# A change to a kernel

A Trainium2 kernel in raw Bass. Each change is traced through the code before it is run; then its result is given, and at the end why.

## The inputs

The reference program's inputs, by name, type and shape:

~~~text
x: float32 [6250, 128]
src: int32 [106250]
dst: int32 [106250]
edge_attr_64: float32 [106250, 64]
edge_weight: float32 [106250]
L0_gnn_We1: float32 [64, 128]
L0_gnn_be1: float32 [128]
L0_gnn_We2: float32 [128, 128]
L0_gnn_be2: float32 [128]
L0_gnn_Wt: float32 [1, 128]
L0_gnn_bt: float32 [128]
L0_gnn_Wn1: float32 [256, 128]
L0_gnn_bn1: float32 [128]
L0_gnn_Wn2: float32 [128, 128]
L0_gnn_bn2: float32 [128]
~~~

## The kernel

This version passes the check below. Parts that the changes do not touch are left out, as marked.

~~~python
from contextlib import ExitStack
import concourse.bass as bass
from concourse import mybir
ALU = mybir.AluOpType
ACT = mybir.ActivationFunctionType
AX_X = mybir.AxisListType.X
# ... lines 7 to 12 stand in the diff
SP_ENGINE = mybir.EngineType.SP
P = 128
TILES = 4
GE = TILES * P
SG = 4
SE = SG * GE
W = 64
EPS = 1e-5
NEWTON = 3
NEWTON_START = 0x5f375a86
RSTD_STEPS = 3 + 3 * NEWTON
ROOT_BY = 8.0 / 3.0
BT = 4
XCH = 2
RING = 4
PAIR = 2
PE2 = PAIR * GE
EF_LAG, MSG_LAG, H_LAG, SUM_LAG, ADD_LAG, SUPER_LAG = 1, 2, 3, 3, 4, 6
RAW, RAW_BEFORE = 8, 4
ORDER = [0, 2, 1, 3]
SRC_AT = 7
W1, IDS = W + 1, 13
# ... lines 35 to 43 stand in the diff
    E, F = edge_attr.shape
    SUPERS = 1 + E // SE
    G = SUPERS * SG
    SHARED = SUPERS * SE - E
    PAIRS = G // PAIR
    BODY = 4
    SLOTS = PAIR * BODY
    TURNS = SUPERS // 2
    FIRST_TURN = -(-(SPARE.stop + MSG_LAG) // BODY)
    SPAN_TABLES = 4
    SUFFIX_STEPS = next(n for n in range(16) if 1 << n >= SUPERS)
    STEPS = PAIRS + SUPER_LAG - 1
    ROWS = [P, G - P]
    BN = BT * P
    FULL = N // BN
    LAST = N - FULL * BN
    BLOCKS = [(P, BT)] * FULL + [(LAST, 1)]
    CHUNKS = FULL // XCH
    JOBS = BLOCKS + [(P, BT)] * RAW_BEFORE
    ZERO = -(-(N + W) // len(BLOCKS))
# ... lines 64 to 66 left out
    table = nc.dram_tensor("node_table", (N, C), F32).ap()
    spans_dram = nc.dram_tensor("spans_dram", (G, 2), I32).ap()
    with ExitStack() as ctx:
# ... lines 70 to 73 left out
        def sem(name):
            return ctx.enter_context(nc.semaphore(name))
# ... lines 76 to 82 left out
        be1_c, be2_c, wt_c, bt_c = (sb(n, [P, 1]) for n in ("be1_c", "be2_c", "wt_c", "bt_c"))
# ... lines 84 to 88 left out
        acc = sb("acc", [P, 2, N + W])
# ... lines 90 to 92 left out
        src_rows = sb("src_rows", [P, 2, GE], I32)
        dst_rows = sb("dst_rows", [P, 2, GE], I32)
# ... lines 95 to 98 left out
        dst_e = sb("dst_e", [P, G, TILES])
        dst_more = sb("dst_more", [P, TILES])
        spans = sb("spans", [1, G, 2], I32)
        widths = sb("widths", [1, G])
        widest = sb("widest", [1, SUPERS], I32)
        widest_all = sb("widest_all", [1, 1], I32)
        least_from = sb("least_from", [1, 2, 2 * SUPERS])
        lowest = sb("lowest", [1, SUPERS], I32)
        ea = [sb(f"ea{i}", [P, SG, TILES * F]) for i in range(2)]
        ew = [sb(f"ew{i}", [P, SG, GE]) for i in range(2)]
        eaT = sb("eaT", [P, 2, PAIR * 2 * P])
        h1 = sb("h1", [P, 2, PE2])
# ... lines 111 to 116 stand in the diff
        onehot = sb("onehot", [P, 2, PAIR * TILES, W1])
        onehot_more = sb("onehot_more", [P, TILES, W])
        found = sb("found", [P, BODY, PAIR, 2, W])
        hits_more = sb("hits_more", [P, W])
        ids_f = h[:, 0:4, :].rearrange("p (a b) e -> p a b e", a=2)
        table_sb = ([h1[:, b // 2, b % 2 * GE:(b % 2 + 1) * GE] for b in range(RING)] + [tw[:, 0, 0:GE]]
                    + [gathered[:, b, :] for b in range(SLOTS)])
        raw_rows = ([h[:, SLOTS - RAW_BEFORE + g, :] for g in range(RAW_BEFORE)]
                    + [raw_own[:, g, :] for g in range(RAW - RAW_BEFORE)])
        raw_pairs = [h[:, 4:6, :], h[:, 6:8, :], raw_own[:, 0:2, :], raw_own[:, 2:4, :]]
        xT = efw[:, :, :].rearrange("p a (b t n) -> p (a b) t n", b=2, t=BT)
        staged_sums, staged_counts = staged_own[:, 0, :], staged_own[:, 1, :]
        y_rows = staged_own[:, 2, :].rearrange("p (t c) -> p t c", c=C)
        psH = psum("psH", [P, 2, GE])
# ... lines 131 to 141 left out
        end_banks = [psT[:, 0:C], psE[:, 1, 0:C], psH[:, 0, 0:C], psH[:, 1, 0:C]]
        ids_banks = [[psH[:, 0, :], psH[:, 1, :]], [psM[:, 0, :], psM[:, 1, :]]]
        raw_bank = psS[:, :]
        raw_xT = onehot[:, 1, :, :].rearrange("p t w -> p (t w)")[:, 0:GE]
        wn1_in, weights_in, late_in, src_in, dst_in = (
            sem(n) for n in ("wn1_in", "weights_in", "late_in", "src_in", "dst_in"))
        x_in = [sem(f"x_in{i}") for i in range(CHUNKS + 1)]
        table_out = [sem(f"table_out{i}") for i in range(3)]
        span_out, spans_in = sem("span_out"), sem("spans_in")
        ea_in = [sem(f"ea_in{i}") for i in range(BODY)]
        ew_in = [sem(f"ew_in{i}") for i in range(BODY)]
        raw_e_in = [sem(f"raw_e_in{i}") for i in range(3)]
        raw_in = [sem(f"raw_in{i}") for i in range(RAW)]
        gather_in = [[sem(f"gather_in{i}_{part}") for part in range(2)] for i in range(BODY)]
# ... lines 156 to 161 stand in the diff
        ident_ready, zero_ready, window_ids_ready, tables_zero = (
            sem(n) for n in ("ident_ready", "zero_ready", "window_ids_ready", "tables_zero"))
        xT_ps, xT_ready, table_ps, table_ready = (sem(n) for n in ("xT_ps", "xT_ready", "table_ps", "table_ready"))
        raw_xT_ps, raw_xT_ready, raw_ps, raw_ready = (
            sem(n) for n in ("raw_xT_ps", "raw_xT_ready", "raw_ps", "raw_ready"))
        src_cast, dst_cast, dst_moved = sem("src_cast"), sem("dst_cast"), sem("dst_moved")
        dst_shifted = sem("dst_shifted")
        src_ps, dst_ps, src_e_ready, dst_e_ready = (
            sem(n) for n in ("src_ps", "dst_ps", "src_e_ready", "dst_e_ready"))
        span_found, span_ready, spans_ready = (sem(n) for n in ("span_found", "span_ready", "spans_ready"))
        eaT_ps, eaT_ready, h1_ps, h1_ready, tw_ready = (
            sem(n) for n in ("eaT_ps", "eaT_ready", "h1_ps", "h1_ready", "tw_ready"))
        ef_ps, efw_ready, msg_ps, pre_ready, h_ready = (
            sem(n) for n in ("ef_ps", "efw_ready", "msg_ps", "pre_ready", "h_ready"))
        onehot_ready, hits_ready, last_counted = (sem(n) for n in ("onehot_ready", "hits_ready", "last_counted"))
        sum_ps, sums_ready, acc_added, y_copied = (
            sem(n) for n in ("sum_ps", "sums_ready", "acc_added", "y_copied"))
        last_pre, last_h = sem("last_pre"), sem("last_h")
        more_first, more_onehot, more_moved, more_hits, more_counted, more_sum, more_added = (
            sem(n) for n in ("more_first", "more_onehot", "more_moved", "more_hits", "more_counted", "more_sum",
                             "more_added"))
        staged, lowest_step, mean_var_ready = sem("staged"), sem("lowest_step"), sem("mean_var_ready")
        end_ps, end_y = sem("end_ps"), sem("end_y")
        end_staged, end_root, end_step = sem("end_staged"), sem("end_root"), sem("end_step")
        mean_var = sb("mean_var", [P, BT + 1, 2])
        var, half, rstd, shift = (sb(n, [P, BT + 1]) for n in ("var", "half", "rstd", "shift"))
        bits = sb("bits", [P, BT + 1], I32)
        class Room:
            def __init__(self, name, rows, n, at, free, bank, sums, counts, y, x_at):
# ... lines 191 to 193 left out
                self.y_ps, self.y_ready, self.stats_ready, self.moments_ready = (
                    sem(f"{name}_{what}") for what in ("y_ps", "y_ready", "stats_ready", "moments_ready"))
                self.rstd_step, self.shift_ready, self.y_done = (
                    sem(f"{name}_{what}") for what in ("rstd_step", "shift_ready", "y_done"))
# ... lines 198 to 200 left out
        full = Room("full", P, BT, at=slice(0, BT), free=1, bank=psM[:, 0, :], sums=staged_sums, counts=staged_counts, y=y_rows,
                    x_at=lambda b, t, n: x_sb[:, bass.ds(b, 1), t * C:(t + n) * C]
                    .rearrange("p a (t c) -> p (a t) c", c=C))
        last = Room("last", LAST, 1, at=slice(BT, BT + 1), free=0, bank=psE[:, 0, :], sums=sums[:, FULL * BN:N], counts=counts[:, FULL * BN:N],
                    y=tiled(x_sb[0:LAST, FULL, 0:C]), x_at=lambda b, t, n: tiled(x_sb[0:LAST, FULL, t * C:(t + n) * C]))
        block = ctx.enter_context(nc.Block())
        def by_block(a):
            return a[0:FULL * BN].rearrange("(b p t) c -> p b (t c)", p=P, t=BT), a[FULL * BN:N]
        x_blocks, x_last = by_block(x)
        out_blocks, out_last = by_block(out)
        table_blocks, table_last = by_block(table)
        def wait(eng, semaphore, value):
            if not (isinstance(value, int) and value <= 0):
# ... lines 214 to 217 left out
        def live(i, k, lag):
            return not isinstance(i, int) or 0 <= i * BODY + k - lag < PAIRS
        def upto(n):
            return min(n, PAIRS) if isinstance(n, int) else n
        def super_at(i, k):
            return i * 2 + (k - SUPER_LAG) // 2
        def super_live(i, k):
            return k % 2 == 0 and (not isinstance(i, int) or 0 <= super_at(i, k) < SUPERS)
# ... lines 226 to 235 left out
        def main_loop(eng, engine, step, finish, end, held):
            checked[engine] = False
# ... lines 238 to 242 left out
            most = nc.values_load(widest_all[0:1, 0:1], engines=(engine,), min_val=0, max_val=N - 1)
# ... lines 244 to 249 left out
            with eng.Else():
                checked[engine] = True
# ... lines 252 to 273 left out
        def lowest_of(engine, i):
            return nc.values_load(lowest[0:1, bass.ds(i * 2 - 2, 1)], engines=(engine,), min_val=0, max_val=N - 1)
        def finish_one(eng, blocks, low, work, last):
            b = eng.snap(blocks, min_val=0, max_val=FULL)
            with eng.If(low - b * BN >= BN):
                work(eng.snap(blocks, min_val=0, max_val=FULL - 1))
                if last:
                    eng.reg_add(blocks, blocks, 1)
        def widest_of(engine, m):
            return nc.values_load(widest[0:1, bass.ds(m, 1)], engines=(engine,), min_val=0, max_val=N - 1)
        def span_of(engine, g):
            return (nc.values_load(spans[0:1, bass.ds(g, 1), 0], engines=(engine,), min_val=0, max_val=N - 1),
                    nc.values_load(spans[0:1, bass.ds(g, 1), 1], engines=(engine,), min_val=0, max_val=N - 1))
        def least_of(engine, g):
            return nc.values_load_multi_w_load_instructions(
                spans[0:1, bass.ds(g, PAIR), 0], engines=(engine,), min_val=0, max_val=N - 1,
# ... lines 290 to 299 stand in the diff
            at = (p if p < SPARE.start else p - len(SPARE)) % BODY * PAIR
            return gathered[:, at:at + PAIR, :]
        def landing(p, part):
            if p in SPARE:
                return spare_in[p - SPARE.start][part], 16 * PART[part]
            n = p if p < SPARE.start else p - len(SPARE)
            return gather_in[n % BODY][part], n // BODY * (16 * PART[part])
        def added_for(p):
            if p >= CLOSE_FROM:
                return p - 1
            if p in SPARE:
                return RAW_BEFORE // PAIR + p - SPARE.start + 1
# ... lines 312 to 316 left out
        col, row = "(c a) -> c a", "(a c) -> a c"
        loads_first = [(wn1[:, :, :], Wn1.rearrange("(a k) c -> k a c", k=P)),
                       (bn1_all[:, :], bn1.rearrange(row, a=1).to_broadcast([P, C]))]
        loads_act = [(we1[0:F, :], We1), (we1[F:2 * F, :], We1), (be1_c[:, :], be1.rearrange(col, a=1)),
# ... lines 321 to 323 left out
        loads_late = [(wn2[:, :], Wn2), (bn2_all[:, :], bn2.rearrange(row, a=1).to_broadcast([P, C]))]
        N_WEIGHTS = len(loads_act) + len(loads_sp)
        @block.sync
        def _(sp):
            def load_x(c):
                sp.dma_start(x_sb[:, c * XCH:(c + 1) * XCH, :],
                             x_blocks[:, c * XCH:(c + 1) * XCH, :]).then_inc(x_in[c], 16)
            def load_rows(tile, a, landed):
                last, first, second = by_group(a)
                for to, of in ((tile[0:SG, 0, :], last), (tile[SG:P, 0, :], first), (tile[0:ROWS[1], 1, :], second)):
                    sp.dma_start(to, of).then_inc(landed, 16)
            def edges_of(n):
                return (E - SE if n < 2 else (n // 2 - 1) * SE) + n % 2 * PE2
            def load_edges(n):
                of = edge_attr[bass.ds(edges_of(n), PE2), :]
                to = ea[n // 2 % 2][:, n % 2 * PAIR:(n % 2 + 1) * PAIR, :]
                if n < RAW // PAIR:
                    sp.dma_start(to, of.rearrange("(g p j) f -> p g (j f)", p=P, j=TILES)).then_inc(ea_in[n % BODY], 16)
                else:
                    sp.dma_start(to.rearrange("p g (j f) -> p (g j) f", j=TILES),
                                 of.rearrange("(t p) f -> p t f", p=P)).then_inc(ea_in[n % BODY], 16)
            def load_weights_of(n):
                sp.dma_start(ew[n // 2 % 2][:, n % 2 * PAIR:(n % 2 + 1) * PAIR, :].rearrange("p g e -> p (g e)"),
                             edge_weight[bass.ds(edges_of(n), PE2)].rearrange("(a e) -> a e", a=1).to_broadcast([P, PE2]))\
                    .then_inc(ew_in[n % BODY], 16)
            def load_raw_e(n, a, b):
                part = src[E - SE:E] if a < SG else src[0:SE]
                sp.dma_start(raw_e[:, a:b, :], part.rearrange("(g p j) -> p g j", p=P, j=TILES)
                             [:, a % SG:(b - 1) % SG + 1, :]).then_inc(raw_e_in[n], 16)
            load_raw_e(0, 0, 2)
            for c in range(CHUNKS):
# ... lines 355 to 357 left out
                if c == 3:
                    load_raw_e(2, 4, 8)
                    load_rows(src_rows, src, src_in)
            sp.dma_start(x_sb[0:LAST, FULL, 0:C], x_last).then_inc(x_in[CHUNKS], 16)
            load_rows(dst_rows, dst, dst_in)
            for to, of in loads_sp:
                sp.dma_start(to, of).then_inc(weights_in, 16)
            for b, (rows, n) in enumerate(BLOCKS):
                sp.wait_ge(table_ready, b + 1)
                sp.dma_start(table_blocks[:, b, :] if b < FULL else table_last,
# ... lines 368 to 371 left out
            load_weights_of(0)
            load_weights_of(1)
            sp.wait_ge(span_ready, 2)
            for r in range(2):
                sp.dma_start(spans_dram[r * P:r * P + ROWS[r], :], span_i[0:ROWS[r], r, :]).then_inc(span_out, 16)
            load_edges(2)
            load_edges(3)
            sp.wait_ge(span_out, 32)
            sp.dma_start(spans[:, :, :], spans_dram.rearrange("(a g) k -> a g k", a=1)).then_inc(spans_in, 16)
            for to, of in loads_late:
                sp.dma_start(to, of).then_inc(late_in, 16)
# ... lines 383 to 405 stand in the diff
            sp.wait_ge(last.y_done, 1)
            sp.dma_start(out_last, x_sb[0:LAST, FULL, 0:C]).then_inc(y_out, 16)
        @block.gpsimd
        def _(pool):
            pool.memset(ident[:, :], 0.0).then_inc(ident_ready, 1)
            pool.wait_ge(ident_ready, 1)
            pool.affine_select(out=ident[:, :], in_=ident[:, :], compare_op=ALU.not_equal, fill=1.0,
                               base=0, pattern=[[-1, P]], channel_multiplier=1).then_inc(ident_ready, 1)
            pool.iota(window_ids[:, :], pattern=[[1, W]], base=0, channel_multiplier=0,
                      allow_small_or_imprecise_dtypes=True).then_inc(window_ids_ready, 1)
            pool.iota(split_ids[:, :, :], pattern=[[IDS, W1 // IDS], [1, IDS + 1]], base=0, channel_multiplier=0,
# ... lines 417 to 419 left out
            def gather_rows(to, rows, index, landed, by=16):
                pool.indirect_dma_start(to, None, rows, bass.IndirectOffsetOnAxis(index, 0)).then_inc(landed, by)
            for g in range(RAW):
                if g % 2 == 0 and g <= SG:
                    pool.wait_ge(raw_e_in[g // 2], 16)
                for t in range(TILES):
                    gather_rows(raw_rows[g][:, t * C:(t + 1) * C], x, raw_e[:, g, ORDER[t]:ORDER[t] + 1], raw_in[g])
            pool.wait_ge(src_e_ready, 2)
            wait_table(pool)
            for p in range(RAW // PAIR, PAIRS):
# ... lines 430 to 432 left out
                for q in range(PAIR):
                    for t in range(TILES):
                        if p in FETCHED + ACT_FETCHED and q * TILES + t == PAIR * TILES - 1:
                            continue
# ... lines 437 to 440 left out
                        gather_rows(rows_of(p)[:, q, t * C:(t + 1) * C], table,
                                    src_e[:, p * PAIR + q, t:t + 1], landed,
                                    32 if p in FETCHED + ACT_FETCHED and q * TILES + t == PAIR * TILES - 2 else 16)
        @block.scalar
        def _(act):
            for to, of in loads_first:
                act.dma_start(to, of).then_inc(wn1_in, 16)
            for to, of in loads_act:
                act.dma_start(to, of).then_inc(weights_in, 16)
            act.wait_ge(zero_ready, 2)
            nc.scalar.activation(shift[:, 0:1], zero_c[:, :], ACT.Sigmoid).then_inc(full.y_done, 1)
            def zero_counts(b):
                at = slice(b * ZERO, min(N + W, (b + 1) * ZERO))
# ... lines 454 to 469 left out
            def place_rows(p):
                act.wait_ge(pre_ready, p - (BODY - 1))
                to = rows_of(p)[:, PAIR - 1, (TILES - 1) * C:TILES * C]
                if p in FETCHED:
                    f = FETCHED.index(p)
                    act.wait_ge(rows_in[f % 2], (f // 2 + 1) * (16 * P))
                    nc.scalar.activation(to, fetched[:, f % 2, :], ACT.Copy).then_inc(placed, 1)
                else:
                    f = ACT_FETCHED.index(p)
                    act.wait_ge(act_rows_in[f % 2], (f // 2 + 1) * (16 * P))
                    nc.scalar.activation(to, act_fetched[:, f % 2, :], ACT.Copy).then_inc(act_placed, 1)
            def fetch_rows(s):
                f, at = divmod(s - ACT_FROM, ACT_STEPS)
# ... lines 483 to 489 stand in the diff
                parts = range(at * ACT_ROWS, min((at + 1) * ACT_ROWS, P))
                rows = numbers_of(ACT_ENGINE, ACT_FETCHED[f], parts)
                for part, row in zip(parts, rows):
                    act.dma_start(act_fetched[part:part + 1, f % 2, :], table[bass.ds(row, 1), :])\
                        .then_inc(act_rows_in[f % 2], 16)
            def relu(at):
                return nc.scalar.activation(at, at, ACT.Relu)
            def last_step(at):
                copy_sums(PAIRS - 2, PAIRS - 2)
                act.wait_ge(last_pre, 1)
                relu(h[:, at, :]).then_inc(last_h, 1)
# ... lines 501 to 506 left out
            def step(i, k):
# ... lines 508 to 510 left out
                        last_step((PAIRS - 1) % BODY * PAIR)
                    return
                if live(i, k, ADD_LAG):
                    copy_sums(s - ADD_LAG, k - ADD_LAG)
                if TILE < k <= TILE + BT // 2 and 1 <= i < TURNS:
                    finish_one(act, blocks, low["now"], lambda b: copy_tiles((k - TILE - 1) * 2), False)
                if live(i, k, H_LAG):
                    g = s - H_LAG
                    at = g % BODY * PAIR
                    act.wait_ge(pre_ready, g + 1)
                    relu(h[:, at:at + PAIR, :].rearrange("p q e -> p (q e)")).then_inc(h_ready, 1)
                if s - 1 in FETCHED + ACT_FETCHED:
# ... lines 523 to 528 stand in the diff
                if s == 0:
                    act.wait_ge(table_out[0], 16 * RING)
                    relu_h1(s)
                if s == 1:
                    act.wait_ge(table_out[1], 16 * RING)
                if live(i, k, 0):
                    if s < BODY:
                        for n in ([], [0], [1], [2, 3])[s]:
                            weigh(n)
# ... lines 538 to 544 stand in the diff
            def weigh(s):
                act.wait_ge(ew_in[s % BODY], s // BODY * 16 + 16)
                wait(act, efw_ready, s - 1)
                of = ew[s // 2 % 2][:, s % 2 * PAIR:(s % 2 + 1) * PAIR, :]
                to = tw[:, s % 2, :]
                if s < RAW // PAIR:
                    to = to.rearrange("c (o q i p) -> c q o i p", o=2, q=PAIR, i=2)
                    of = of.rearrange("c q (p i o) -> c q o i p", i=2, o=2)
                    parts = [(to[:, q, :, :, :], of[:, q, :, :, :]) for q in range(PAIR)]
                else:
                    parts = [(to.rearrange("c (o m p) -> c o m p", o=2, p=P),
                              of.rearrange("c q (i o p) -> c o (q i) p", i=2, o=2))]
                for to, of in parts:
                    made = nc.scalar.activation(to, of, ACT.Sigmoid, bias=bt_c[:, :], scale=wt_c[:, :])
                made.then_inc(tw_ready, 1)
            def relu_h1(s):
                act.wait_ge(h1_ps, s + 1)
                nc.scalar.activation(h1[:, s % 2, :], psH[:, :, :].rearrange("p r e -> p (r e)"), ACT.Relu,
                                     bias=be1_c[:, :]).then_inc(h1_ready, 1)
# ... lines 564 to 576 left out
            def store_block(b):
                act.wait_ge(full.y_done, b * BT + (BT + full.free))
                act.dma_start(out_blocks[:, bass.ds(b, 1), :], x_sb[:, bass.ds(b, 1), :]).then_inc(y_out, 16)
            def stage(b):
                for to, of in ((staged_counts, counts), (staged_sums, sums)):
                    nc.scalar.activation(to.rearrange("c (t p) -> c t p", t=BT),
                                         of[:, bass.ds(b * BN, BN)].rearrange("c (p t) -> c t p", t=BT), ACT.Copy)\
                        .then_inc(staged, 1)
            def stage_half(b):
                nc.scalar.activation(staged_sums.rearrange("c (t p) -> c t p", t=BT)[:, BT // 2:BT, :],
                                     sums[:, bass.ds(b * BN, BN)].rearrange("c (p t) -> c t p", t=BT)[:, BT // 2:BT, :],
# ... lines 588 to 599 left out
            b = act.snap(blocks, min_val=0, max_val=FULL)
            with act.If(b < FULL):
                b = act.snap(blocks, min_val=0, max_val=FULL - 1)
# ... lines 603 to 607 left out
                nc.scalar.activation(half[:, :], mean_var[:, :, 1], ACT.Sqrt, bias=eps_c[:, :],
# ... lines 609 to 616 left out
        def _(pe):
            def transpose_ids(a, b):
                rows = ids_f[0:ROWS[b], a, b, :].rearrange("g (j p) -> g j p", j=TILES)
                for q, j in enumerate(ORDER):
                    mm = nc.tensor.transpose(ids_banks[a][b][:, q * P:q * P + ROWS[b]], rows[:, j, :],
                                             ident[0:ROWS[b], 0:ROWS[b]])
                if a == 1 and b == 0:
                    rows = ids_f[0:RAW, a, b, :].rearrange("g (p j) -> g j p", j=TILES)
                    for q, j in enumerate(ORDER):
# ... lines 626 to 628 left out
            def transpose_x(b):
# ... lines 630 to 635 left out
                of = x_sb[0:rows, b, :] if b < len(BLOCKS) else raw_rows[b - len(BLOCKS)]
                for q in range(n):
                    mm = nc.tensor.transpose(xT_banks[b % 2][:, q * P:q * P + rows],
                                             of[:, q * C:(q + 1) * C], ident[0:rows, 0:rows])
# ... lines 640 to 668 left out
            def more_windows(m, s, k, wide):
                with pe.If(wide >= W):
                    wait(pe, efw_ready, upto(s - EF_LAG))
                    if isinstance(m, int) and m == SUPERS - 1:
# ... lines 673 to 675 left out
                    for q in range(SG):
                        lo, hi = span_of(PE_ENGINE, m * SG + q)
                        with pe.If(hi - lo >= W):
                            with pe.Fori(lo + W, hi + 1, W):
                                pe.reg_add(windows, windows, 1)
                                n = pe.snap(windows, min_val=1)
# ... lines 682 to 691 left out
            def node_tiles(b, t):
# ... lines 693 to 695 left out
                for q in range(2):
                    mm = multiply_tile(P, full, slice((t + q) * P, (t + q + 1) * P), y_ps[:, q * C:(q + 1) * C])
# ... lines 698 to 703 left out
            def step(i, k):
# ... lines 705 to 707 left out
                raw = isinstance(i, int) and i == 0
                if k == TILE and not (isinstance(i, int) and not 1 <= i < TURNS):
                    low["now"] = lowest_of(PE_ENGINE, i)
                if raw and k == 3:
                    raw_product(3)
                    pe.wait_ge(late_in, 32)
                if live(i, k, 0):
# ... lines 715 to 721 left out
                if raw and k < 3:
                    raw_transposes(k)
                if raw and k == 0:
# ... lines 725 to 728 left out
                late_sums = isinstance(i, int) and s in (SUM_LAG, PAIRS + 1)
                if not late_sums:
                    sums_step(i, k, s)
                if live(i, k, MSG_LAG):
                    g = s - MSG_LAG
                    if isinstance(i, int) and g == PAIRS - 1:
                        pe.wait_ge(pre_ready, PAIRS - 1)
                    if raw and k == MSG_LAG:
                        pe.wait_ge(dst_e_ready, 2)
                    pe.wait_ge(efw_ready, g + 1)
                    for q in range(PAIR):
                        for t in range(TILES):
                            at = t // 2 * (PAIR * 2) + q * 2 + t % 2
                            of = slice(at * P, (at + 1) * P)
                            mm = nc.tensor.matmul(psM[:, q, t * P:(t + 1) * P], efw[:, (k - MSG_LAG) % 2, of],
                                                  wn1[:, 1, :], start=True, stop=True)
                    mm.then_inc(msg_ps, 1)
                if raw and k == SUM_LAG:
                    pe.wait_ge(raw_ready, RAW - RAW_BEFORE)
                if late_sums:
                    sums_step(i, k, s)
# ... lines 750 to 755 stand in the diff
                        mm = nc.tensor.matmul(psH[:, a, :], we1[a * F:(a + 1) * F, :],
                                              eaT[a * F:(a + 1) * F, k % 2, :], start=True, stop=True)
                    mm.then_inc(h1_ps, 1)
                if raw and k in (0, 2):
                    raw_product(k)
                if live(i, k, EF_LAG):
# ... lines 762 to 769 stand in the diff
                    mm.then_inc(ef_ps, 1)
                if raw and k == 1:
                    raw_product(1)
                if raw and k == 2:
                    raw_transposes(3)
            def sums_step(i, k, s):
                if live(i, k, SUM_LAG) and not (isinstance(i, int) and s - SUM_LAG == PAIRS - 1):
                    pe.wait_ge(h_ready, s - SUM_LAG + 1)
                if TILE <= k < TILE + BT // 2 and not (isinstance(i, int) and not 1 <= i < TURNS):
                    finish_one(pe, blocks, low["now"], lambda b: node_tiles(b, (k - TILE) * 2), k > TILE)
                if live(i, k, SUM_LAG):
                    g = s - SUM_LAG
                    if isinstance(i, int) and g == PAIRS - 1:
# ... lines 783 to 797 left out
            def multiply_counts():
                pe.wait_ge(last_counted, 2 * PAIR)
                nc.tensor.matmul(last.bank[0:LAST, 0:C], counts[:, FULL * BN:N], bn2_all[:, :], start=True, stop=False)
                b = pe.snap(blocks, min_val=0, max_val=FULL)
                with pe.If(b < FULL):
                    b = pe.snap(blocks, min_val=0, max_val=FULL - 1)
# ... lines 804 to 808 left out
            def follow_gathers(s, part):
                p = s - MSG_LAG
                if isinstance(p, int) and RAW // PAIR <= p < PAIRS - 1:
                    landed, count = landing(p, part)
# ... lines 813 to 828 left out
            def finish_all(b):
                pe.wait_ge(staged, b * 2 + 2)
                pe.nop(nofuse=True)
                for q in range(BT):
                    at = slice(q * P, (q + 1) * P)
                    mm = multiply_tile(P, full, at, full.bank[:, at])
                mm.then_inc(full.y_ps, 1)
            def end():
# ... lines 837 to 840 left out
                nc.tensor.matmul(last.bank[0:LAST, 0:C], sums[:, FULL * BN:N], wn2[:, :], start=False, stop=True)\
                    .then_inc(last.y_ps, 1)
                b = pe.snap(blocks, min_val=0, max_val=FULL)
                with pe.If(b < FULL):
                    b = pe.snap(blocks, min_val=0, max_val=FULL - 1)
# ... lines 846 to 858 left out
        def _(dve):
            def cast(a, rows, b, done):
                nc.vector.tensor_copy(ids_f[0:ROWS[b], a, b, :], rows[0:ROWS[b], b, :]).then_inc(done, 1)
            def spread(ids, a, b, ready):
                nc.vector.tensor_copy(ids[:, b * P:b * P + ROWS[b], :].rearrange("p g q -> p q g"),
                                      ids_banks[a][b].rearrange("p (q g) -> p q g", q=TILES)[:, :, 0:ROWS[b]])\
                    .then_inc(ready, 1)
            def find_spans(b):
                for n, op in enumerate((ALU.min, ALU.max)):
                    nc.vector.tensor_reduce(span_f[0:ROWS[b], b, n:n + 1], ids_f[0:ROWS[b], 1, b, :], AX_X, op)\
                        .then_inc(span_found, 1)
            def move_ids(b):
                nc.vector.tensor_scalar(ids_f[0:ROWS[b], 1, b, :], ids_f[0:ROWS[b], 1, b, :],
                                        span_f[0:ROWS[b], b, 0:1], None, ALU.subtract).then_inc(dst_shifted, 1)
            def add_bias(to, bank):
                rows, n = to.shape[0], to.shape[1] // C
                return nc.vector.tensor_tensor(
                    tiled(to), tiled(bank[0:rows, 0:n * C]),
                    bn1_all[0:rows, :].rearrange("p (a c) -> p a c", a=1).to_broadcast([rows, n, C]), ALU.add)
# ... lines 878 to 882 left out
            def find_lowest():
# ... lines 884 to 886 left out
                nc.vector.memset(least_from[:, :, :], float(N)).then_inc(lowest_step, 1)
# ... lines 888 to 902 left out
            def ids_part(b):
                if b == 5:
                    dve.wait_ge(src_in, 48)
                    for r in range(2):
                        cast(0, src_rows, r, src_cast)
# ... lines 908 to 910 left out
                if b == 10:
                    dve.wait_ge(dst_in, 48)
                    for r in range(2):
                        cast(1, dst_rows, r, dst_cast)
# ... lines 915 to 917 left out
                if b == 14:
                    dve.wait_ge(span_found, 4)
                    for r in range(2):
                        nc.vector.tensor_copy(span_i[0:ROWS[r], r, :], span_f[0:ROWS[r], r, :]).then_inc(span_ready, 1)
# ... lines 922 to 937 left out
            def dst_of(g):
                return dst_e[:, bass.ds(g, 1), :].rearrange("p a t -> p (a t)")
# ... lines 940 to 944 left out
            def add_tiles(to, hot):
                return nc.vector.tensor_reduce(to, hot.rearrange("p t w -> p w t"), AX_X, ALU.add)
            def add_at(to, lo, what):
                at = to[:, bass.ds(lo, W)]
                return nc.vector.tensor_tensor(at, at, what, ALU.add)
            def add_found(lo, place, q):
                at = acc[:, :, bass.ds(lo, W)]
                return nc.vector.tensor_tensor(at, at, found[:, place, q, :, :], ALU.add)
            def more_windows(m, s, wide):
                with dve.If(wide >= W):
                    dve.wait_ge(acc_added, upto(s - ADD_LAG) * PAIR)
                    if isinstance(s, int) and s > PAIRS + 1:
                        dve.wait_ge(last_counted, 2 * PAIR)
                    for q in range(SG):
                        lo, hi = span_of(DVE_ENGINE, m * SG + q)
                        with dve.If(hi - lo >= W):
                            dve.reg_add(wide_groups, wide_groups, 1)
                            nc.vector.tensor_scalar(dst_more[:, :], dst_of(m * SG + q), -float(W), None, ALU.add)\
                                .then_inc(more_first, 1)
                            dve.wait_ge(more_first, dve.snap(wide_groups, min_val=1))
                            dve.nop(nofuse=True)
                            with dve.Fori(lo + W, hi + 1, W) as at:
                                dve.reg_add(windows, windows, 1)
                                n = dve.snap(windows, min_val=1)
                                find_hits(onehot_more[:, :, :], dst_more[:, :]).then_inc(more_onehot, 1)
                                dve.wait_ge(more_onehot, n)
                                nc.vector.tensor_scalar(dst_more[:, :], dst_more[:, :], -float(W), None, ALU.add)\
# ... lines 972 to 981 left out
            def make_pre(to, of, rows):
                return nc.vector.tensor_tensor(to, of, rows, ALU.add)
# ... lines 984 to 988 left out
                        split_ids[:, :, 0:IDS], dst[:, t:t + 1], None, ALU.is_equal)
                made.then_inc(onehot_ready, 1)
            def hits(g, k):
                dve.wait_ge(onehot_ready, (g + 1) * PAIR)
                nc.vector.tensor_reduce(
                    found[:, (k - MSG_LAG) % BODY, :, 1, :],
                    onehot[:, (k - MSG_LAG) % 2, :, 0:W].rearrange("p (q t) w -> p q w t", q=PAIR), AX_X, ALU.add)\
                    .then_inc(hits_ready, 1)
            def second_layer(g, k):
                dve.wait_ge(ef_ps, g + 1)
                nc.vector.scalar_tensor_tensor(efw[:, (k - EF_LAG) % 2, :],
# ... lines 1000 to 1005 stand in the diff
                dve.wait_ge(msg_ps, g + 1)
                if isinstance(g, int) and g < RAW // PAIR:
                    rows = raw_pairs[g]
                    if g < RAW_BEFORE // PAIR:
                        dve.wait_ge(table_ready, len(BLOCKS) + (g + 1) * PAIR)
                    else:
                        dve.wait_ge(raw_ready, (g + 1) * PAIR - RAW_BEFORE)
                else:
                    slot = (place - len(SPARE)) % BODY * PAIR
                    rows = rows_of(g) if isinstance(g, int) else gathered[:, slot:slot + PAIR, :]
                    for part in range(2):
                        landed, count = (landing(g, part) if isinstance(g, int)
                                         else (gather_in[slot // PAIR][part], (i - 1) * (16 * PART[part])))
                        dve.wait_ge(landed, count)
                make_pre(h[:, at, :], psM[:, :, :], rows).then_inc(pre_ready, 1)
            def step(i, k):
                s = i * BODY + k
                if isinstance(i, int) and s == RAW - RAW_BEFORE - 1:
                    add_raw_bias(s)
                if checked[DVE_ENGINE] and super_live(i, k):
                    more_windows(super_at(i, k), s, widest_of(DVE_ENGINE, super_at(i, k)))
                    if isinstance(i, int) and super_at(i, k) == SUPERS - 1:
                        stage_first_counts()
                if isinstance(i, int) and s > PAIRS:
                    last_step(s)
                    return
                if live(i, k, ADD_LAG):
# ... lines 1033 to 1037 left out
                if live(i, k, MSG_LAG):
                    g = s - MSG_LAG
                    if isinstance(g, int) and g == 0:
                        dve.wait_ge(dst_e_ready, 2)
                    hot(g, k, 0)
                if live(i, k, ADD_LAG):
# ... lines 1044 to 1046 left out
                if live(i, k, MSG_LAG):
                    hot(s - MSG_LAG, k, 1)
                    hits(s - MSG_LAG, k)
                if isinstance(i, int) and s == PAIRS:
                    dve.wait_ge(sum_ps, PAIRS - 2)
                    for q in range(PAIR):
                        hot(PAIRS - 1, k + 1, q)
                    hits(PAIRS - 1, k + 1)
                    for n in range(PAIRS - 3, PAIRS):
                        last_lows[n] = least_of(DVE_ENGINE, n * PAIR)
                    second_layer(PAIRS - 1, k)
                    pre(PAIRS - 2, i, k)
                    return
                if isinstance(i, int) and s == 0:
                    for r in range(2):
# ... lines 1062 to 1067 stand in the diff
                    add_raw_bias(2)
                if live(i, k, EF_LAG):
                    if isinstance(i, int) and s < ADD_LAG:
                        dve.wait_ge(tw_ready, s - EF_LAG + 1)
                    second_layer(s - EF_LAG, k)
                if isinstance(i, int) and s == 1:
                    add_raw_bias(1)
                    find_lowest()
                if k < BODY - 1 and live(i, k + 1, ADD_LAG):
                    ahead[k + 1] = least_of(DVE_ENGINE, (s + 1 - ADD_LAG) * PAIR)
            last_lows = {}
            def last_step(s):
# ... lines 1080 to 1111 left out
            def add_sums(g, q, of):
                dve.wait_ge(acc_added, g * PAIR + q)
                add_at(sums, last_lows[g][q], of).then_inc(acc_added, 1)
            def pre_tile(at, t):
                of = slice(t * C, (t + 1) * C)
                dve.wait_ge(last_gather_in[1 + t], 16)
                make_pre(h[:, at, of], psM[:, 1, of], rows_of(PAIRS - 1)[:, 1, of]).then_inc(last_pre, 1)
# ... lines 1119 to 1122 left out
            def stage_one(b, to, of):
                nc.vector.tensor_copy(to.rearrange("c (t p) -> c t p", t=BT),
                                      of[:, bass.ds(b * BN, BN)].rearrange("c (p t) -> c t p", t=BT))\
# ... lines 1126 to 1129 left out
            def stage_first_counts():
                b = dve.snap(blocks, min_val=0, max_val=FULL)
                with dve.If(b < FULL):
                    dve.wait_ge(last_counted, 2 * PAIR)
                    dve.nop(nofuse=True)
                    stage_one(dve.snap(blocks, min_val=0, max_val=FULL - 1), staged_counts, counts)
            def make_y(room, b, n, product):
                nc.vector.scalar_tensor_tensor(room.y, room.x_at(b, 0, n), 2.0, product,
                                               ALU.mult, ALU.add).then_inc(room.y_ready, 1)
# ... lines 1139 to 1149 left out
            def start_scale(room, b, at):
                nc.vector.tensor_scalar(var[0:room.rows, at], mean_var[0:room.rows, at, 1], EPS, None, ALU.add)\
# ... lines 1152 to 1156 left out
                nc.vector.tensor_scalar(rstd[0:room.rows, at].bitcast(I32), bits[0:room.rows, at], -1.0,
                                        float(NEWTON_START), ALU.mult, ALU.add).then_inc(room.rstd_step, 1)
            def newton(room, b, at, n):
                before = b * RSTD_STEPS + (3 + 3 * n)
                to, own, x = half[0:room.rows, at], rstd[0:room.rows, at], var[0:room.rows, at]
# ... lines 1162 to 1166 left out
                nc.vector.scalar_tensor_tensor(own, to, 1.5, own, ALU.add, ALU.mult).then_inc(room.rstd_step, 1)
# ... lines 1168 to 1176 left out
            def end_scale(b):
                nc.vector.tensor_scalar(var[:, :], mean_var[:, :, 1], EPS, None, ALU.add).then_inc(end_step, 1)
                dve.wait_ge(end_root, 1)
                nc.vector.reciprocal(rstd[:, :], half[:, :]).then_inc(end_step, 1)
                dve.wait_ge(end_step, 2)
                nc.vector.scalar_tensor_tensor(half[:, :], rstd[:, :], ROOT_BY * ROOT_BY, var[:, :], ALU.mult, ALU.mult)\
                    .then_inc(end_step, 1)
                dve.wait_ge(end_step, 3)
                nc.vector.tensor_tensor(half[:, :], half[:, :], rstd[:, :], ALU.mult).then_inc(end_step, 1)
                dve.wait_ge(end_step, 4)
                nc.vector.scalar_tensor_tensor(half[:, :], half[:, :], -10.0 / 3.0, half[:, :], ALU.add, ALU.mult)\
                    .then_inc(end_step, 1)
                dve.wait_ge(end_step, 5)
                nc.vector.scalar_tensor_tensor(rstd[:, :], half[:, :], 5.0, rstd[:, :], ALU.add, ALU.mult)\
                    .then_inc(full.rstd_step, RSTD_STEPS)
                find_shift(full, b, slice(0, BT + 1))
            def make_row(room, b, t):
                nc.vector.tensor_scalar(room.x_at(b, t, 1), room.y[:, t:t + 1, :],
                                        rstd[0:room.rows, room.at][:, t:t + 1], shift[0:room.rows, room.at][:, t:t + 1],
                                        ALU.mult, ALU.add).then_inc(room.y_done, 1)
# ... lines 1197 to 1204 left out
            def finish(i, k):
                if k == SCALE and not (isinstance(i, int) and not 2 <= i <= TURNS):
                    finish_one(dve, blocks, lowest_of(DVE_ENGINE, i - 1), block_scale, True)
                if k == STAGE and not (isinstance(i, int) and not 1 <= i < TURNS):
                    low["now"] = lowest_of(DVE_ENGINE, i)
                if k == Y and not (isinstance(i, int) and not 1 <= i < TURNS):
# ... lines 1211 to 1215 left out
            def end_tile(b, t):
                return nc.vector.scalar_tensor_tensor(full.y[:, t:t + 1, :], full.x_at(b, t, 1), 2.0,
                                                      tiled(end_banks[t]), ALU.mult, ALU.add)
# ... lines 1219 to 1227 left out
            def end():
                dve.wait_ge(acc_added, G)
                b = dve.snap(blocks, min_val=0, max_val=FULL)
                with dve.If(b < FULL):
                    b = dve.snap(blocks, min_val=0, max_val=FULL - 1)
                    nc.vector.tensor_copy(
                        staged_sums.rearrange("c (t p) -> c t p", t=BT)[:, 0:BT // 2, :],
                        sums[:, bass.ds(b * BN, BN)].rearrange("c (p t) -> c t p", t=BT)[:, 0:BT // 2, :])\
# ... lines 1236 to 1273 left out
def kernel(**inputs):
# ... lines 1275 to 1280 left out
    for name in _INS:
        a = _np.ascontiguousarray(inputs[name])
# ... lines 1283 to 1289 left out
~~~

## The check

Each version is built for the chip and then run in the instruction-level simulator with its race detector on. The run must end, and the outputs must be finite and agree with the reference within bounds. A version can fail by a data race, a semaphore race, a deadlock, NaN or inf, wrong values, a read of memory that it has not written, or a refusal by the build. The simulator fills memory that was never written with NaN and refuses most reads of bytes that still belong to an earlier tile.

## Change 1, to the kernel above

~~~diff
--- before.py
+++ after.py
@@ -7,6 +7,7 @@
 F32 = mybir.dt.float32
 BF16 = mybir.dt.bfloat16
 I32 = mybir.dt.int32
+I16 = mybir.dt.int16
 DVE_ENGINE = mybir.EngineType.DVE
 PE_ENGINE = mybir.EngineType.PE
 ACT_ENGINE = mybir.EngineType.Activation
@@ -35,9 +36,10 @@
 PART = (6, PAIR * TILES - 6)
 CLOSE_FROM = 20
 SPARE = range(8, 10)
-FETCH_ROWS, FETCH_STEPS = 13, 10
-FETCHED = list(range(17, 98, FETCH_STEPS))
-ACT_ROWS, ACT_STEPS, ACT_FROM = 8, 16, 6
+FETCH_ROWS, FETCH_FROM, FETCH_TILES = 14, 11, 10
+FETCHED = [FETCH_FROM + (-(-(f + 1) * P // FETCH_ROWS)) - 4 for f in range(FETCH_TILES)]
+PACK_AT, HALF = 4, 1 << 16
+ACT_ROWS, ACT_STEPS, ACT_FROM = 10, 13, 6
 ACT_FETCHED = list(range(ACT_FROM + ACT_STEPS, 103, ACT_STEPS))
 def gnn_kernel(nc, x, src, dst, edge_attr, edge_weight, We1, be1, We2, be2, Wt, bt, Wn1, bn1, Wn2, bn2, out):
     N, C = x.shape
@@ -111,6 +113,7 @@
         tw = sb("tw", [P, 2, PE2])
         efw = sb("efw", [P, 2, PE2])
         gathered = sb("gathered", [P, SLOTS, GE])
+        packed = dst_rows[:, :, 2 * C:2 * C + P // 2]
         act_fetched = dst_rows[:, 0, 0:2 * C].bitcast(F32).rearrange("p (a c) -> p a c", c=C)
         fetched = sb("fetched", [P, 2, C])
         h = sb("h", [P, SLOTS, GE])
@@ -156,6 +159,7 @@
         spare_in = [[sem(f"spare_in{i}_{part}") for part in range(2)] for i in SPARE]
         rows_in = [sem(f"rows_in{i}") for i in range(2)]
         placed, act_placed = sem("placed"), sem("act_placed")
+        rows_packed = sem("rows_packed")
         act_rows_in = [sem(f"act_rows_in{i}") for i in range(2)]
         last_gather_in = [sem(f"last_gather_in{i}") for i in range(1 + TILES)]
         y_out = sem("y_out")
@@ -290,10 +294,15 @@
                 skip_runtime_bounds_check_because="the least of the group's nodes, which the inputs bound")[1]
         def numbers_of(engine, p, parts):
             g = p * PAIR + PAIR - 1
-            return nc.values_load_multi_w_load_instructions(
-                src_rows[g % P:g % P + 1, g // P, :].rearrange("a (j p) -> a j p", j=TILES)
-                [:, ORDER[TILES - 1], parts.start:parts.stop], engines=(engine,), min_val=0, max_val=N - 1,
-                skip_runtime_bounds_check_because="the edge's source node, which the inputs bound")[1]
+            words = nc.values_load_multi_w_load_instructions(
+                packed[g % P:g % P + 1, g // P, parts.start // 2:parts.stop // 2], engines=(engine,),
+                min_val=0, max_val=(N - 1) * (HALF + 1),
+                skip_runtime_bounds_check_because="two numbers of the edges' source nodes, which the inputs bound")[1]
+            for word in words:
+                second = word // HALF
+                for row in (word - second * HALF, second):
+                    yield nc.s_assert_within(row, 0, N - 1,
+                                             skip_runtime_bounds_check_because="half of a word, a source node's number")
         def rows_of(p):
             if p in SPARE:
                 return raw_own[:, (p - SPARE.start) * PAIR:(p - SPARE.start + 1) * PAIR, :]
@@ -383,23 +392,22 @@
             load_weights_of(2)
             load_weights_of(3)
             def fetch_rows(n):
-                f, at = divmod(n - (FETCHED[0] - FETCH_STEPS + 4), FETCH_STEPS)
-                if not 0 <= f < len(FETCHED) or at * FETCH_ROWS >= P:
-                    return
-                if f == 0 and at == 0:
+                first = (n - FETCH_FROM) * FETCH_ROWS
+                if n == FETCH_FROM:
+                    sp.wait_ge(rows_packed, 2)
                     wait_table(sp)
-                if at == 0 and f > 1:
-                    sp.wait_ge(placed, f - 1)
-                parts = range(at * FETCH_ROWS, min((at + 1) * FETCH_ROWS, P))
-                rows = numbers_of(SP_ENGINE, FETCHED[f], parts)
-                for part, row in zip(parts, rows):
-                    sp.dma_start(fetched[part:part + 1, f % 2, :], table[bass.ds(row, 1), :])\
-                        .then_inc(rows_in[f % 2], 16)
+                for f in range(FETCH_TILES):
+                    parts = range(max(first - f * P, 0), min(first + FETCH_ROWS - f * P, P))
+                    if n < FETCH_FROM or not parts:
+                        continue
+                    if parts.start == 0 and f > 1:
+                        sp.wait_ge(placed, f - 1)
+                    for part, row in zip(parts, numbers_of(SP_ENGINE, FETCHED[f], parts)):
+                        sp.dma_start(fetched[part:part + 1, f % 2, :], table[bass.ds(row, 1), :])\
+                            .then_inc(rows_in[f % 2], 16)
             for n in range(BODY, PAIRS):
                 sp.wait_ge(eaT_ps, n - BODY + 1)
                 load_edges(n)
-                if n == BODY:
-                    sp.wait_ge(src_in, 48)
                 fetch_rows(n)
                 sp.wait_ge(tw_ready, n - BODY + 1)
                 load_weights_of(n)
@@ -483,7 +491,7 @@
                 if not 0 <= f < len(ACT_FETCHED) or at * ACT_ROWS >= P:
                     return
                 if f == 0 and at == 0:
-                    act.wait_ge(src_in, 48)
+                    act.wait_ge(rows_packed, 2)
                     wait_table(act)
                 if at == 0 and f > 1:
                     act.wait_ge(act_placed, f - 1)
@@ -523,6 +531,8 @@
                     place_rows(s - 1)
                 if live(i, k, 0):
                     act.wait_ge(eaT_ps, s + 1)
+                    if s > BODY:
+                        act.wait_ge(h1_ps, s - 1)
                     nc.scalar.activation(eaT[:, k % 2, :], psT[:, :], ACT.Copy).then_inc(eaT_ready, 1)
                 if s < RAW - RAW_BEFORE - 1:
                     copy_raw(s)
@@ -538,7 +548,7 @@
                     else:
                         weigh(s)
                         fetch_rows(s)
-                    if s:
+                    if 0 < s < BODY:
                         relu_h1(s)
                 if s == RAW - RAW_BEFORE - 2:
                     copy_raw(s + 1)
@@ -750,6 +760,8 @@
                 if live(i, k, 0):
                     follow_gathers(s, 0)
                     pe.wait_ge(eaT_ready, s + 1)
+                    if not raw:
+                        pe.wait_ge(h1_ready, s)
                     if raw and k == 0:
                         pe.wait_ge(src_e_ready, 2)
                     for a in range(2):
@@ -762,8 +774,8 @@
                     if raw and k == EF_LAG:
                         pe.wait_ge(table_ready, len(JOBS))
                         pe.wait_ge(h1_ready, 1)
-                    if isinstance(i, int) and s - EF_LAG == PAIRS - 1:
-                        pe.wait_ge(h1_ready, PAIRS)
+                    if not raw:
+                        pe.wait_ge(h1_ready, s - EF_LAG + 1)
                     for r in range(2):
                         mm = nc.tensor.matmul(psE[:, r, :], we2[:, :], h1[:, (k - EF_LAG) % 2, r * GE:(r + 1) * GE],
                                               start=True, stop=True)
@@ -1000,6 +1012,15 @@
                                                psE[:, :, :].rearrange("p r e -> p (r e)"), be2_c[:, :],
                                                tw[:, (k - EF_LAG) % 2, :], ALU.add, ALU.mult)\
                     .then_inc(efw_ready, 1)
+            def pack_numbers():
+                last_tile = slice(ORDER[TILES - 1] * P, (ORDER[TILES - 1] + 1) * P)
+                for b in range(2):
+                    nc.vector.tensor_copy(packed[0:ROWS[b], b, :].bitcast(I16), src_rows[0:ROWS[b], b, last_tile])\
+                        .then_inc(rows_packed, 1)
+            def first_layer(g, k):
+                dve.wait_ge(h1_ps, g + 1)
+                nc.vector.tensor_scalar(h1[:, k % 2, :], psH[:, :, :].rearrange("p r e -> p (r e)"), be1_c[:, :], 0.0,
+                                        ALU.add, ALU.max).then_inc(h1_ready, 1)
             def pre(g, i, k):
                 place = (k - MSG_LAG) % BODY
                 at = slice(place * PAIR, (place + 1) * PAIR)
@@ -1062,6 +1083,10 @@
                         dve.wait_ge(dst_ps, 1 + r)
                         spread(dst_e, 1, r, dst_e_ready)
                     add_raw_bias(0)
+                if isinstance(i, int) and s == PACK_AT:
+                    pack_numbers()
+                if live(i, k, 0) and not (isinstance(i, int) and s < BODY):
+                    first_layer(s, k)
                 if live(i, k, MSG_LAG):
                     pre(s - MSG_LAG, i, k)
                 if isinstance(i, int) and s == 2:
~~~

### Trace

1. The diff, hunk by hunk.
   - Constants: `I16` is added. `FETCH_ROWS` goes 13 to 14, and `FETCHED` becomes a computed list of 10 pairs. `ACT_ROWS, ACT_STEPS` become 10 and 13, so `ACT_FETCHED` changes.
   - `packed` is a view of `dst_rows`, columns 256 to 320 of both planes (C is 128, since TILES*C fills GE). Semaphore `rows_packed` is new.
   - `numbers_of` becomes a generator that loads packed words and splits each in two.
   - SP `fetch_rows` runs over a continuous stream of rows, and the `src_in` wait in its loop goes. The ACT one waits `rows_packed` instead of `src_in`.
   - ACT gains an `h1_ps` wait before the `eaT` copy, and `relu_h1` runs only for s below 4.
   - PE gains `h1_ready` waits before the psH and psE matmuls.
   - DVE gains `pack_numbers` (s == 4) and `first_layer` (s >= 4).

2. Lists by hand. `FETCHED[f]` is 11 + ceil((f+1)*128/14) - 4. The ceilings for f = 0 to 9 are 10, 19, 28, 37, 46, 55, 64, 74, 83, 92, so the list is 17, 26, 35, 44, 53, 62, 71, 81, 90, 99. For f = 6, 7*128 = 896 = 64*14 exactly, which gives 71. `ACT_FETCHED` is range(19, 103, 13): 19, 32, 45, 58, 71, 84, 97. Pair 71 stands in both lists. The former lists (17, 27, ..., 97 and 22, 38, ..., 102) shared no number. What does a shared pair do? Step 7 follows it.

3. Packing. `tensor_copy` from int32 `src_rows` to the int16 view fills 128 halves in 64 words per row. `last_tile` is columns 384 to 512, the same tile the old `ORDER[TILES - 1]` indexing took. Are the numbers representable? `acc` holds 2*(N+W) fp32 per partition, 8 bytes per node, so N must be below about 26600 to fit the 208 KiB that the Trainium skill gives as usable SBUF. They are therefore below 32768, and also within the 2^24 that the Vector engine's fp32 arithmetic keeps exact. The largest word, (N-1)*65537, fits 31 bits. The low half is the even row and the high half the odd one; `word - second * HALF` and `second` are yielded in that order. Range ends: 14, 10 and 128 are even, so `parts.start // 2` loses nothing.

4. Do the packed bytes clash? `act_fetched` is columns 0 to 256 of plane 0, and `packed` starts at 256. The earlier readers of `dst_rows` are the casts on DVE; the ids they wrote went on to PE, and DVE waited `dst_ps` at s == 0, before s == 4. `src_rows` had landed by `dve.wait_ge(src_in, 48)` on that same queue. Both SP and ACT wait `rows_packed` for 2, which is both copies. Generator laziness moves the loads to the first `zip` step, still after those waits.

5. `first_layer` against its neighbours. At s = 4, PE waits `h1_ready` 4, met by ACT's four `relu_h1` calls, then writes psH and raises `h1_ps` to 5; DVE waits 5. Is `h1[:, 0]` free then? Its reader was the psE matmul of pair 2, and `second_layer(2)` in DVE's step 3 waited `ef_ps` 3. For s = 50, pair 48's matmul was covered by `ef_ps` 49 in step 49. The operands, PSUM in and SBUF out with a [P,1] scalar, are legal on the Vector engine. Increments of `h1_ready` from two engines stay ordered, as DVE's first needs `h1_ps` 5, which needs `h1_ready` 4.

6. The `eaT` slot and cycles. At s = 5 ACT waits `h1_ps` 4, the matmul of pair 3 that read `eaT[:, 1]`. At s = 4, `relu_h1(3)` on ACT had waited `h1_ps` 4, past pair 2's reader. PE step s: msg of s-2 needs `efw_ready` s-1, from DVE step s-1; psH(s) needs `h1_ready` s, from DVE step s-1; psE(s-1) needs `h1_ready` s again. DVE step s then needs psH(s), then `msg_ps` s-1, then `ef_ps` s. PE issues those without needing DVE's step s, so no cycle comes from this part.

7. Pair 71, followed through. ACT runs `if s - 1 in FETCHED + ACT_FETCHED` and places the pair; inside `place_rows(71)` the test `if p in FETCHED` is taken, with f = 6, so the increment is `placed`. The else branch, the only printed site of `.then_inc(act_placed, 1)`, is skipped. ACT nevertheless fetched 128 rows for its own tile 4, since `fetch_rows` indexes `ACT_FETCHED[4]` without regard to `FETCHED`; that costs nothing by itself.

   Count `act_placed`: pairs 19, 32, 45, 58 give 4 by s = 59. At s = 71, `divmod(71 - 6, 13)` is (5, 0), which waits `act_placed` for 4 and passes. At s = 72 the count stays 4. At s = 84, `divmod(78, 13)` is (6, 0), and 6 < 7, so `act.wait_ge(act_placed, f - 1)` asks for 5.

8. Who could bring the fifth? The next else-branch placement is pair 84, reached at s = 85 on the ACT stream itself, behind the wait. Could it sit before it? In step 84 the placement test concerns pair 83, which is in neither list, so no. ACT is stuck at s = 84: `relu`, `eaT` copies and `weigh` stop, and PE, DVE and SP then stop on their waits for `eaT_ready`, `h_ready` and `tw_ready`. Does the loop reach 84? Both lists name pairs up to 99, and `s - 1 in FETCHED` works with plain numbers, so these steps are unrolled Python trips. The unseen lines of `follow_gathers` and of the pool loop may also use `placed` and `act_placed`, but they cannot place rows on ACT's behalf.

9. SP's stream. Tile 6 ends at row 896, n = 11 + 63 = 74, and placement of 71 occurs at ACT s = 72, needing `rows_in[0]` at 4*2048. Does SP n = 74 depend on ACT s = 72? SP at n waits `eaT_ps` n - 3 = 71 and `tw_ready` n - 4 of the previous trip, so it runs four pairs ahead. That closes without a cycle.

10. Weighing. Layer one, packing and buffer reuse are ordered by the lines above. The shared pair 71 leaves `act_placed` one short on every schedule, and ACT waits for an increment that only its own later step would make. The forecast is a deadlock, whether found at build or in simulation.

Verdict before the run: it deadlocks (chance of passing: 4 in 100).

### Result

The version deadlocked.

~~~text
DeadlockException: Deadlock detected!
simulate(): machine quiescent with 5 timeline(s) still parked — deadlock:
  Core 0: ACT waits for an instruction of its own.
  The program has branches, so an instruction said to be still to come may never run.
  Core 0: ACT is stuck at I-25095 (TensorLoad, kernel.py:297): act_placed (Sem151) is 4 and must be >= 5. ACT I-25225 (Activation, kernel.py:488) would add 1, but comes 35 instructions after this wait, on the same engine; 1 more instruction would add to it.
  Core 0: PL is stuck at I-14320 (EventSemaphore, just before kernel.py:429): pre_ready (Sem192) is 83 and must be >= 84. DVE I-40208 (TensorTensor, kernel.py:995) would add 1, but comes 16 instructions after I-40181, where DVE is stuck; 32 more instructions would add to it.
  Core 0: SP is stuck at I-10506 (DMACopy, kernel.py:355): tw_ready (Sem188) is 85 and must be >= 86. ACT I-25231 (Activation, kernel.py:568) would add 1, but comes 39 instructions after I-25095, where ACT is stuck; 18 more instructions would add to it.
  Core 0: PE is stuck at I-48471 (FusedRegOps, just after kernel.py:729): h_ready (Sem193) is 82 and must be >= 83. ACT I-25222 (Activation, kernel.py:504) would add 1, but comes 33 instructions after I-25095, where ACT is stuck; 20 more instructions would add to it.
  Core 0: DVE is stuck at I-40181 (EventSemaphore, just before kernel.py:964): sums_ready (Sem198) is 81 and must be >= 82. ACT I-25220 (Activation, kernel.py:477) would add 1, but comes 32 instructions after I-25095, where ACT is stuck; 21 more instructions would add to it.
~~~

## Trying a fix

Step 7 found it: pair 71, in both lists, raises `placed` only. The message's `act_placed` at 4, needing 5, is ACT's wait before I-25095; I-25225, which would add 1, comes 35 instructions later. Disjoint lists are needed; `ACT_FROM` at 7 leaves SP's stream alone.

~~~diff
--- before.py
+++ after.py
@@ -40,5 +40,5 @@
 FETCHED = [FETCH_FROM + (-(-(f + 1) * P // FETCH_ROWS)) - 4 for f in range(FETCH_TILES)]
 PACK_AT, HALF = 4, 1 << 16
-ACT_ROWS, ACT_STEPS, ACT_FROM = 10, 13, 6
+ACT_ROWS, ACT_STEPS, ACT_FROM = 10, 13, 7
 ACT_FETCHED = list(range(ACT_FROM + ACT_STEPS, 103, ACT_STEPS))
 def gnn_kernel(nc, x, src, dst, edge_attr, edge_weight, We1, be1, We2, be2, Wt, bt, Wn1, bn1, Wn2, bn2, out):
~~~

`ACT_FETCHED` becomes 20, 33, 46, 59, 72, 85, 98, disjoint from `FETCHED`. Tile f starts at s = 7 + 13f, ends at 19 + 13f and is placed at 21 + 13f, so each `act_placed` wait follows its increment on ACT. Seven tiles remain, and the first fetch is later, after packing. The risk is a left-out use of these lists, or a fault past pair 84 that the deadlock hid; both look smaller than the repair's certainty. Chance of passing: 86 in 100.

The patched version passed the check.

The run confirms the forecast: with the lists disjoint, the check passes, and no second fault shows behind pair 84; the patched version was not run on a chip. The patch cures the fault and adds no wait. It keeps the change's row counts and spacing; each of ACT's fetches, and the pair it serves, comes one step later, the first fetch at s = 7 and no longer at 6. The printed code nowhere asserts that the lists are disjoint; `place_rows` would be a place for that.

## Why change 1 failed

The rule comes from the code and the message: an in-order queue cannot get past a wait when every increment that could still meet it stands behind it on that queue. In the kernel before the change the two lists were disjoint, so each ACT tile raised `act_placed` once and each wait found its increment already made.

A chip would hang as well (not run): the Trainium skill's page on debugging hangs names unsatisfiable semaphore waits as a cause of hangs.

The trace in hindsight. The forecast was right. Steps 2, 7 and 8 decided it. Step 8 has two slips. "Both lists name pairs up to 99": `ACT_FETCHED` ends at 97. "PE, DVE and SP then stop on their waits for `eaT_ready`, `h_ready` and `tw_ready`": PE stood on `h_ready`, DVE on `sums_ready`, SP on `tw_ready`, and PL on `pre_ready`. Its claim that the loop is unrolled through 84 leans on left-out lines; the message settles that ACT got there, and that no unseen line had supplied the fifth increment.

To carry over. When a change re-spaces two lists that one if/else over membership dispatches on, list both in full and look for shared entries, then count each branch's semaphore against the waits that assume one increment per entry.
